# A change to a kernel

A Trainium2 kernel in raw Bass. Each change is traced through the code before it is run; then its result is given, and at the end why.

## The inputs

From the reference program:

~~~python
kernel_name = 'mk_dlrm_tower_d1_rec_r8_b0b5d6'
~~~

The reference program's inputs, by name, type and shape:

~~~text
dense_ctx: float32 [2048, 16]
ids: int32 [2048, 27]
tbl_0: float32 [1250, 128]
tbl_1: float32 [125000, 128]
tbl_2: float32 [12500, 128]
tbl_3: float32 [1000, 128]
tbl_4: float32 [1250, 128]
tbl_5: float32 [1000, 128]
tbl_6: float32 [1250, 128]
tbl_7: float32 [1250, 128]
tbl_8: float32 [1250, 128]
tbl_9: float32 [1250, 128]
tbl_10: float32 [12500, 128]
tbl_11: float32 [1250, 128]
tbl_12: float32 [1250, 128]
tbl_13: float32 [1250, 128]
tbl_14: float32 [12500, 128]
tbl_15: float32 [12500, 128]
tbl_16: float32 [12500, 128]
tbl_17: float32 [1000, 128]
tbl_18: float32 [12500, 128]
tbl_19: float32 [12500, 128]
tbl_20: float32 [1250, 128]
tbl_21: float32 [1000, 128]
tbl_22: float32 [12500, 128]
tbl_23: float32 [1250, 128]
tbl_24: float32 [1000, 128]
tbl_25: float32 [1250, 128]
tbl_26: float32 [1250, 128]
W_top1: float32 [367, 512]
b_top1: float32 [512]
W_top2: float32 [512, 256]
b_top2: float32 [256]
W_top3: float32 [256, 1]
~~~

## The kernel

This version passes the check below. Lines that stand in the diff are not repeated here, as marked.

~~~python
from contextlib import ExitStack
import numpy as np
import concourse.bass as bass
from concourse import mybir
F32 = mybir.dt.float32
F32R = mybir.dt.float32r
I32 = mybir.dt.int32
U32 = mybir.dt.uint32
ALU = mybir.AluOpType
ACT = mybir.ActivationFunctionType
P = 128
BATCH = 2048
FEATURES = 27
DIM = 128
DENSE = 16
# ... lines 16 to 70 stand in the diff
LOW_SLOTS = -(-(HIGH - 1) // STRIPS)
SLOTS = LOW_SLOTS + CHUNKS
K2 = HIDDEN1 // P
M2 = HIDDEN2 // P
MOVES = HIGH - 1
def place(i):
    strip = (i - 1) % STRIPS
    return strip, SLOTS - len(range(strip, PAIR_COLS, STRIPS)) + (i - 1) // STRIPS
def homes():
    filled = {i: i for i in range(HIGH, FEATURES)}
    found = {}
    def put(name, n, high):
        strip, slot = place(high)
        found[name] = strip, slot - LOW_SLOTS, filled[high]
        filled[high] += n
    put(0, DENSE, STRIP - DENSE)
    for low in reversed(range(1, HIGH)):
        put(low, low, min(filled, key=lambda i: (filled[i], i)))
    assert all(PAIR_COLS <= n <= STRIP for n in filled.values())
    return found
HOMES = homes()
ALL_LOWS = list(range(1, HIGH)) + [0]
def lows_of(chunk):
    return [low for low in ALL_LOWS if HOMES[low][1] == chunk]
LAST_ORDER = [2, 1, 0]
POOL_LAST_0, SP_LAST_0 = lows_of(0)[:2], lows_of(0)[2:]
def contraction_rows():
    def pair(i, j):
        hi, lo = max(ORDER[i], ORDER[j]), min(ORDER[i], ORDER[j])
        return hi * (hi - 1) // 2 + lo
    rows = [None] * (CHUNKS * P)
    for i in range(1, FEATURES):
        if i < HIGH:
            strip, chunk, first = HOMES[i]
        else:
            strip, chunk, first = place(i)[0], place(i)[1] - LOW_SLOTS, 0
        at = chunk * P + STRIP * strip + first
        rows[at:at + i] = [pair(i, j) for j in range(i)]
    strip, chunk, first = HOMES[0]
    at = chunk * P + STRIP * strip + first
# ... lines 111 to 117 stand in the diff
        def sb(name, shape, dtype=F32):
            return ctx.enter_context(nc.sbuf_tensor(name, shape, dtype))
# ... lines 120 to 133 stand in the diff
        w2_sb = sb("w2_sb", [P, K2, HIDDEN2])
        vectors = sb("vectors", [P, K2 + 2 * M2])
        b1_sb, b2_sb, w3_sb = vectors[:, 0:K2], vectors[:, K2:K2 + M2], vectors[:, K2 + M2:K2 + 2 * M2]
        y_row = sb("y_row", [1, COLS])
        work = sb("work", [P, max(SLOTS + K2 + M2, (RAW_SLOTS - 1) * MAX_CHUNKS * DIM // COLS), COLS])
        pair_cols = work[:, 0:SLOTS, :]
        low_cols, zt = work[:, 0:LOW_SLOTS, :], work[:, LOW_SLOTS:SLOTS, :]
        h1, h2 = work[:, SLOTS:SLOTS + K2, :], work[:, SLOTS + K2:SLOTS + K2 + M2, :]
        work_flat = work[:, :, :].rearrange("p a b -> p (a b)")
        raw = [work_flat[:, s * MAX_CHUNKS * DIM:(s + 1) * MAX_CHUNKS * DIM] for s in range(RAW_SLOTS - 1)]
        raw.append(w1_sb[:, :, :].rearrange("p a b -> p (a b)"))
        fill_ps = [ctx.enter_context(nc.psum_tensor(f"fill_ps{i}", [P, 512], F32)) for i in range(FILL_RING)]
        pair_ps = [ctx.enter_context(nc.psum_tensor(f"pair_ps{i}", [P, 512], F32)) for i in range(2)]
        mlp_ps = [ctx.enter_context(nc.psum_tensor(f"mlp_ps{i}", [P, 512], F32)) for i in range(2)]
# ... lines 148 to 165 stand in the diff
        pair_moved_v = sem("pair_moved_v")
        pair_moved_a = sem("pair_moved_a")
        zt_clear = sem("zt_clear")
        z_in = sem("z_in")
        z_last_in = [sem(f"z_last_in{c}") for c in range(CHUNKS)]
        dense_in = sem("dense_in")
        w_in = sem("w_in")
        h1_full = sem("h1_full")
        h1_done = sem("h1_done")
        h2_full = sem("h2_full")
        h2_done = sem("h2_done")
        y_full = sem("y_full")
# ... lines 178 to 233 stand in the diff
                at = bank // TILE_BANKS * P + s * STRIP + bank % TILE_BANKS * BANK_ROWS
                for q in range(STRIPS):
                    last = copy(pair_cols[STRIP * q:STRIP * q + PAIR_COLS, place(q + 1)[1]:, at:at + BANK_ROWS],
                                frm[:, q::STRIPS, :])
# ... lines 238 to 334 stand in the diff
                                                start=(c == 0), stop=(c == CHUNKS - 1))
# ... lines 336 to 535 stand in the diff
    nc = bacc.Bacc("TRN2", target_bir_lowering=False, num_devices=1)
    arrays = {}
    def dram(name, array):
        array = np.ascontiguousarray(array)
        arrays[name] = array
        return nc.dram_tensor(name, array.shape, mybir.dt.from_np(array.dtype), kind="ExternalInput").ap()
    def by_tile(columns):
# ... lines 543 to 556 stand in the diff
    for row, source in enumerate(contraction_rows()):
        if source is not None:
            w1_np[row] = inputs["W_top1"][source]
    w1 = dram("w1_d", w1_np)
    w2 = dram("w2_d", inputs["W_top2"])
    vectors = dram("vectors_d", np.concatenate(
        [np.asarray(inputs[name]).reshape(-1, P).T for name in ("b_top1", "b_top2", "W_top3")], axis=1))
    out = nc.dram_tensor("out_d", (1, BATCH), F32, kind="ExternalOutput").ap()
    build(nc, ids, ids_hot, tables, dense, w1, w2, vectors, out)
    result = run_bass_kernel_spmd(nc, [arrays], core_ids=[0])
    return np.ascontiguousarray(result.results[0]["out_d"].reshape(TILES, P).T).reshape(BATCH, 1)
~~~

## The check

Each version is built for the chip and then run in the instruction-level simulator with its race detector on. The run must end, and the outputs must be finite and agree with the reference within bounds. A version can fail by a data race, a semaphore race, a deadlock, NaN or inf, wrong values, a read of memory that it has not written, or a refusal by the build. The simulator fills memory that was never written with NaN and refuses most reads of bytes that still belong to an earlier tile. The race detector takes semaphore waits and drains, with what follows from them, as order. Queue order serves between TensorE's matmuls and transposes, except in the row-tile case below; on another engine it does not order a compute instruction's write after an earlier compute instruction's read, whatever the distance. It also counts as data races, when nothing orders them, two engines on one PSUM bank and 32-partition quadrant, reads included; two matmuls from different row tiles of one tiling mode into one bank and quadrant; and two Pool instructions in which different Q7 cores both read or both write the same 16 partitions, the cores being counted from each operand's start partition. A wait on an engine's compute instruction covers its earlier compute instructions. Most reads of SBUF or PSUM bytes last written under another tensor's name are refused, padding included.

## Change 1, to the kernel above

~~~diff
--- before.py
+++ after.py
@@ -16,55 +16,76 @@
 VOCAB = [1250, 125000, 12500, 1000, 1250, 1000, 1250, 1250, 1250, 1250, 12500, 1250, 1250, 1250,
          12500, 12500, 12500, 1000, 12500, 12500, 1250, 1000, 12500, 1250, 1000, 1250, 1250]
 HIDDEN1, HIDDEN2 = 512, 256
-N_HOT = 9
-EARLY_HOT = (9, 9)
-LATE_HOT = (8, 9)
-HOT = sorted(range(FEATURES), key=lambda f: (VOCAB[f], f))[:N_HOT]
-N_SWING = N_HOT - min(EARLY_HOT + LATE_HOT)
-COLD = [f for f in range(FEATURES) if f not in HOT] + HOT[N_HOT - N_SWING:]
-N_COLD = len(COLD)
-ORDER = COLD + HOT[:N_HOT - N_SWING]
-HOT_ROWS = P
-HOT_CHUNKS = [-(-VOCAB[f] // HOT_ROWS) for f in HOT]
-MAX_CHUNKS = max(HOT_CHUNKS)
-CHUNK_AT = [sum(HOT_CHUNKS[:k]) for k in range(N_HOT)]
-ALL_CHUNKS = sum(HOT_CHUNKS)
+N_HOT = [10] * 8
+MOST_HOT, LEAST_HOT = max(N_HOT), min(N_HOT)
+HOT = sorted(range(FEATURES), key=lambda f: (VOCAB[f], f))[:MOST_HOT]
+COLD = [f for f in range(FEATURES) if f not in HOT] + HOT[LEAST_HOT:]
+ORDER = COLD + HOT[:LEAST_HOT]
+MOST_COLD = FEATURES - LEAST_HOT
+CHUNKS_OF = [-(-VOCAB[f] // P) for f in HOT]
+CHUNK_AT = [sum(CHUNKS_OF[:k]) for k in range(MOST_HOT)]
+ALL_CHUNKS = sum(CHUNKS_OF)
+MAX_CHUNKS = max(CHUNKS_OF)
+WIDTHS = sorted(set(CHUNKS_OF))
 TILES = BATCH // P
 GROUP_TILES = 2
 COLS = GROUP_TILES * P
 GROUPS = TILES // GROUP_TILES
-HOT_RING = 3
 STRIPS = 4
 STRIP = P // STRIPS
 PAIR_COLS = FEATURES - 1
 BANK_ROWS = 16
 PAIR_BANKS = COLS // (STRIPS * BANK_ROWS)
 TILE_BANKS = PAIR_BANKS // GROUP_TILES
-TILE_FILLS = [(c, min(4, N_COLD - c)) for c in range(0, N_COLD, 4)]
-HOT_FILLS = [(k, min(2, N_HOT - k)) for k in range(0, N_HOT, 2)]
-N_TF, N_HF = len(TILE_FILLS), len(HOT_FILLS)
 FILL_RING = 4
+IDS_RING = 6
+ONE_HOT_RING = 20
 RAW_SLOTS = 4
-def cold_count(n_hot):
-    return FEATURES - n_hot
-def tile_fills(n_hot):
-    return [(c, min(n, cold_count(n_hot) - c)) for c, n in TILE_FILLS]
-def hot_fills(n_hot):
-    return HOT_FILLS[:-(-n_hot // 2)]
-def fills(n_hot):
-    return GROUP_TILES * N_TF + len(hot_fills(n_hot))
-def order(first, last, n_hot):
-    hot = [("hot", j) for j in range(len(hot_fills(n_hot)))]
-    if first:
-        return (hot[:3] + [("tile", 0)] + hot[3:]
-                + [("pairs", 0), ("pairs", 1), ("tile", 1), ("pairs", 2), ("pairs", 3)])
-    start = (hot[:4] + [("tile", 0)] + hot[4:]
-             + [("layer", 1), ("pairs", 0), ("layer", 2), ("tile", 1), ("pairs", 1)])
-    if last:
-        return start + [("pairs", 2), ("pairs", 3), ("layer", 3)]
-    return start + [("layer", 3), ("pairs", 2), ("pairs", 3)]
 WARM = 10
-AHEAD = 3
+def hot_fills(g):
+    return [(k, min(2, N_HOT[g] - k)) for k in range(0, N_HOT[g], 2)]
+def cold_fills(g):
+    n = FEATURES - N_HOT[g]
+    return [(c, min(4, n - c)) for c in range(0, n, 4)]
+def order():
+    steps = []
+    for g in range(GROUPS):
+        hot = [("hot", g, j) for j in range(len(hot_fills(g)))]
+        cold = [[("cold", g, t, j) for j in range(len(cold_fills(g)))] for t in range(GROUP_TILES)]
+        if g == 0:
+            steps += hot[:3] + cold[0] + hot[3:] + [("pairs", g, 0)] + cold[1][:2] + [("pairs", g, 1)] + cold[1][2:]
+        else:
+            b = g - 1
+            steps += [hot[0], ("pairs", b, 2), hot[1], ("pairs", b, 3), hot[2]] + cold[0][:2] + [hot[3]] + cold[0][2:4]
+            steps += hot[4:] + cold[0][4:] + [("layer1", b), ("pairs", g, 0)] + cold[1][:2]
+            steps += [("layer2", b, 0), ("pairs", g, 1)] + cold[1][2:] + [("layer2", b, 1), ("layer3", b)]
+    return steps + [("pairs", GROUPS - 1, 2), ("pairs", GROUPS - 1, 3)]
+STEPS = order()
+def numbered(*kinds):
+    return {step: n for n, step in enumerate(s for s in STEPS if s[0] in kinds)}
+FILL = numbered("hot", "cold")
+HOT_FILL = numbered("hot")
+COLD_FILL = numbered("cold")
+BANK = numbered("pairs")
+NEXT_HOT = {a: b for a, b in zip(list(HOT_FILL), list(HOT_FILL)[1:])}
+def halves(k):
+    n = CHUNKS_OF[k]
+    return (0, n // 2), (n // 2, n)
+def one_hot_parts():
+    found, chunk = {}, 0
+    for step in HOT_FILL:
+        k0, n = hot_fills(step[1])[step[2]]
+        for k in range(k0, k0 + n):
+            for half, (c0, c1) in enumerate(halves(k)):
+                found[step, k, half] = len(found), chunk
+                chunk += c1 - c0
+    return found
+PARTS = one_hot_parts()
+PART_ENDS = [first + halves(k)[half][1] - halves(k)[half][0] for (_, k, half), (_, first) in PARTS.items()]
+def parts_through(step):
+    return max(number for (s, _, _), (number, _) in PARTS.items() if s == step) + 1
+def parts_in_the_way(end):
+    return sum(1 for last in ([0] + PART_ENDS)[:-1] if last < end - ONE_HOT_RING)
 PAIRS = FEATURES * (FEATURES - 1) // 2
 CHUNKS = -(-(PAIRS + DENSE) // P)
 HIGH = FEATURES - STRIPS * CHUNKS
@@ -111,7 +132,7 @@
     rows[at:at + DENSE] = range(PAIRS, PAIRS + DENSE)
     return rows
 def wait_count(engine, semaphore, count):
-    if not isinstance(count, int) or count > 0:
+    if count > 0:
         engine.wait_ge(semaphore, count)
 def build(nc, ids, ids_hot, tables, dense, w1, w2, vectors_dram, out):
     with ExitStack() as ctx:
@@ -120,14 +141,13 @@
         def sem(name):
             return ctx.enter_context(nc.semaphore(name))
         ids_sb = sb("ids_sb", [P, TILES * FEATURES], I32)
-        index = sb("index", [P, 2, GROUP_TILES * FEATURES], I32)
-        rows = sb("rows", [P, GROUP_TILES, N_COLD, DIM])
-        hot_ids = sb("hot_ids", [P, 2, N_HOT, COLS], I32)
+        rows = sb("rows", [P, GROUP_TILES, MOST_COLD, DIM])
+        hot_ids = sb("hot_ids", [P, IDS_RING, 2 * COLS], I32)
         table_hi = sb("table_hi", [P, ALL_CHUNKS, DIM], F32R)
         table_lo = sb("table_lo", [P, ALL_CHUNKS, DIM], F32R)
-        one_hot = sb("one_hot", [P, HOT_RING, MAX_CHUNKS, COLS], F32R)
-        first_row_int = sb("first_row_int", [P, 2], I32)
-        first_row = sb("first_row", [P, 2])
+        one_hot = sb("one_hot", [P, ONE_HOT_RING, COLS], F32R)
+        chunk_row_int = sb("chunk_row_int", [P, sum(WIDTHS)], I32)
+        chunk_row = sb("chunk_row", [P, sum(WIDTHS)])
         ident = sb("ident", [P, P])
         et = sb("et", [P, COLS, FEATURES])
         w1_sb = sb("w1_sb", [P, CHUNKS, HIDDEN1])
@@ -148,18 +168,16 @@
         y_ps = mlp_ps[0][0:1, COLS:2 * COLS]
         first_ids_in = sem("first_ids_in")
         ids_in = sem("ids_in")
-        index_ok = sem("index_ok")
-        rows_in = [sem(f"rows_in{s}") for s in range(GROUP_TILES)]
-        gather_tick = sem("gather_tick")
-        hot_ids_in = [sem(f"hot_ids_in{k}") for k in range(2)]
+        rows_in = [[sem(f"rows_in{t}_{j}") for j in range(-(-MOST_COLD // 4))] for t in range(GROUP_TILES)]
+        hot_ids_in = [sem(f"hot_ids_in{s}") for s in range(IDS_RING)]
         raw_in = [sem(f"raw_in{s}") for s in range(RAW_SLOTS)]
         hi_made = sem("hi_made")
         lo_made = sem("lo_made")
         hot_made = sem("hot_made")
         hot_used = sem("hot_used")
         consts = sem("consts")
-        first_row_ok = sem("first_row_ok")
-        hot_ids_local = sem("hot_ids_local")
+        ident_ok = sem("ident_ok")
+        chunk_row_ok = sem("chunk_row_ok")
         cold_full = sem("cold_full")
         fill_moved = sem("fill_moved")
         pair_full = sem("pair_full")
@@ -178,56 +196,36 @@
         y_done = sem("y_done")
         stored = sem("stored")
         N_W = 3
+        LAST = GROUPS - 1
         block = ctx.enter_context(nc.Block())
-        def periods(engine, period, peeled=1):
-            period(0, 0)
-            period(0, 1)
-            with engine.Fori(1, GROUPS // 2 - peeled) as turn:
-                period(turn, 0)
-                period(turn, 1)
-            for turn in range(GROUPS // 2 - peeled, GROUPS // 2):
-                period(turn, 0)
-                period(turn, 1)
-        def complete_zt(engine, i, at, lows, landed):
-            engine.wait_ge(pair_moved_v, (i + 1) * PAIR_BANKS)
-            engine.wait_ge(pair_moved_a, (i + 1) * PAIR_BANKS)
+        def complete_zt(engine, g, lows, landed):
+            engine.wait_ge(pair_moved_v, (g + 1) * PAIR_BANKS)
+            engine.wait_ge(pair_moved_a, (g + 1) * PAIR_BANKS)
             for low in lows:
                 strip, chunk, first = HOMES[low]
                 row = STRIP * strip + first
                 if low == 0:
-                    engine.dma_start(zt[row:row + DENSE, chunk, :], dense[:, bass.ds(at, COLS)]).then_inc(dense_in, 16)
+                    engine.dma_start(zt[row:row + DENSE, chunk, :],
+                                     dense[:, g * COLS:(g + 1) * COLS]).then_inc(dense_in, 16)
                 else:
                     from_row, slot = STRIP * place(low)[0], place(low)[1]
                     engine.dma_start(zt[row:row + low, chunk, :],
                                      low_cols[from_row:from_row + low, slot, :]).then_inc(landed, 16)
-        def steps(turn, h):
-            n = 0
-            for kind, j in order(is_first(turn, h), is_last(2 * turn + h), n_hot(turn, h)):
-                yield (kind, j), n
-                n += {"hot": 1, "tile": N_TF}.get(kind, 0)
-        def is_last(i):
-            return isinstance(i, int) and i == GROUPS - 1
-        def is_first(turn, h):
-            return isinstance(turn, int) and turn == 0 and h == 0
-        def n_hot(turn, h):
-            return (EARLY_HOT if isinstance(turn, int) and turn == 0 else LATE_HOT)[h]
-        def before(turn, h, count):
-            early, late = [count(n) for n in EARLY_HOT], [count(n) for n in LATE_HOT]
-            if isinstance(turn, int) and turn == 0:
-                return sum(early[:h])
-            return turn * sum(late) + (sum(early) - sum(late) + sum(late[:h]))
-        def looked_up(n):
-            return n
+        def gathered(g, t, j):
+            return 16 * sum(cold_fills(i)[j][1] for i in range(g + 1) if j < len(cold_fills(i)))
         def mlp_psum(m):
             return mlp_ps[m // 2][:, (m % 2) * COLS:(m % 2 + 1) * COLS]
         def raw_table(k):
-            return raw[k % RAW_SLOTS][0:HOT_ROWS, 0:HOT_CHUNKS[k] * DIM].rearrange("p (c d) -> p c d", d=DIM)
-        def load_hot_ids(engine, i, h):
-            engine.dma_start(hot_ids[0:HOT_ROWS, h, :, :],
-                             ids_hot[:, bass.ds(i * COLS, COLS)].partition_broadcast(HOT_ROWS)
-                             ).then_inc(hot_ids_in[h], 16)
-        def move_pairs(engine, i, bank, strips, moved, copy):
-            engine.wait_ge(pair_full, i * PAIR_BANKS + bank + 1)
+            return raw[k % RAW_SLOTS][:, 0:CHUNKS_OF[k] * DIM].rearrange("p (c d) -> p c d", d=DIM)
+        def load_hot_ids(engine, step):
+            _, g, j = step
+            k0, n = hot_fills(g)[j]
+            slot = HOT_FILL[step] % IDS_RING
+            engine.dma_start(hot_ids[:, slot, 0:n * COLS],
+                             ids_hot[g, k0 * COLS:(k0 + n) * COLS].partition_broadcast(P)
+                             ).then_inc(hot_ids_in[slot], 16)
+        def move_pairs(engine, g, bank, strips, moved, copy):
+            engine.wait_ge(pair_full, BANK["pairs", g, bank] + 1)
             for s in strips:
                 frm = pair_ps[bank % 2][STRIP * s:STRIP * s + PAIR_COLS, 0:BANK_ROWS * PAIR_COLS].rearrange(
                     "p (r g) -> p g r", r=BANK_ROWS)
@@ -238,97 +236,114 @@
             last.then_inc(moved, 1)
         @block.sync
         def _(sp):
+            def load_table(k):
+                wait_count(sp, lo_made, k - RAW_SLOTS + 1)
+                sp.dma_start(raw[k % RAW_SLOTS][:, 0:CHUNKS_OF[k] * DIM],
+                             tables[HOT[k]].rearrange("(p c) d -> p (c d)", p=P)).then_inc(raw_in[k % RAW_SLOTS], 16)
             sp.dma_start(ids_sb[:, 0:FEATURES], ids[:, 0:FEATURES]).then_inc(first_ids_in, 16)
+            for k in range(3):
+                load_table(k)
             sp.dma_start(ids_sb[:, FEATURES:], ids[:, FEATURES:]).then_inc(ids_in, 16)
-            for k, f in enumerate(HOT):
-                wait_count(sp, lo_made, k - RAW_SLOTS + 1)
-                sp.dma_start(raw[k % RAW_SLOTS][0:HOT_ROWS, 0:HOT_CHUNKS[k] * DIM],
-                             tables[f].rearrange("(p c) d -> p (c d)", p=HOT_ROWS)).then_inc(raw_in[k % RAW_SLOTS], 16)
-            def period(turn, h):
-                i = 2 * turn + h
-                at, last_at = i * COLS, i * COLS - COLS
-                if not isinstance(turn, int):
-                    at, last_at = sp.snap(at), sp.snap(last_at)
-                if is_last(i):
-                    complete_zt(sp, i, at, lows_of(2), z_last_in[2])
-                    complete_zt(sp, i, at, SP_LAST_0, z_in)
-                    store(i - 1, last_at)
-                else:
-                    if not is_first(turn, h):
-                        store(i - 1, last_at)
-                    complete_zt(sp, i, at, ALL_LOWS, z_in)
-            def store(i, at):
-                sp.wait_ge(y_done, i + 1)
-                sp.dma_start(out[0:1, bass.ds(at, COLS)], y_row[0:1, :]).then_inc(stored, 16)
-            periods(sp, period)
-            store(GROUPS - 1, (GROUPS - 1) * COLS)
+            for k in range(3, MOST_HOT):
+                load_table(k)
+            def store(g):
+                sp.wait_ge(y_done, g + 1)
+                sp.dma_start(out[0:1, g * COLS:(g + 1) * COLS], y_row[0:1, :]).then_inc(stored, 16)
+            fills = list(HOT_FILL)
+            for step in STEPS:
+                if step[0] == "hot" and HOT_FILL[step] + IDS_RING < len(fills):
+                    sp.wait_ge(hot_made, parts_through(step))
+                    load_hot_ids(sp, fills[HOT_FILL[step] + IDS_RING])
+                elif step[0] == "pairs" and step[2] == PAIR_BANKS - 1 and step[1] < LAST:
+                    complete_zt(sp, step[1], ALL_LOWS, z_in)
+                elif step[0] == "layer3":
+                    store(step[1])
+            complete_zt(sp, LAST, lows_of(2), z_last_in[2])
+            complete_zt(sp, LAST, SP_LAST_0, z_in)
+            store(LAST)
             sp.wait_ge(stored, 16 * GROUPS)
         @block.gpsimd
         def _(pool):
-            nc.gpsimd.memset(ident[:, :], 0.0).then_inc(consts, 1)
-            for n, chunks in enumerate((min(HOT_CHUNKS), MAX_CHUNKS)):
-                nc.gpsimd.iota(first_row_int[:, n:n + 1], pattern=[[0, 1]], base=0,
-                               channel_multiplier=chunks).then_inc(consts, 1)
-            pool.wait_ge(consts, 3)
+            at = 0
+            for width in WIDTHS:
+                nc.gpsimd.iota(chunk_row_int[:, at:at + width], pattern=[[1, width]], base=0,
+                               channel_multiplier=width).then_inc(consts, 1)
+                at += width
+            nc.gpsimd.memset(ident[:, :], 0.0).then_inc(ident_ok, 1)
+            pool.wait_ge(ident_ok, 1)
             nc.gpsimd.affine_select(out=ident[:, :], in_=ident[:, :], compare_op=ALU.not_equal, fill=1.0, base=0,
-                                    pattern=[[-1, P]], channel_multiplier=1).then_inc(consts, 1)
+                                    pattern=[[-1, P]], channel_multiplier=1).then_inc(ident_ok, 1)
             pool.wait_ge(first_ids_in, 16)
-            def period(turn, h):
+            for g in range(GROUPS):
                 for t in range(GROUP_TILES):
-                    i = 2 * turn + h
-                    tile = i * GROUP_TILES + t
-                    if isinstance(tile, int) and tile == 1:
+                    tile = g * GROUP_TILES + t
+                    if tile == 1:
                         pool.wait_ge(ids_in, 16)
-                    if not is_first(turn, h):
-                        pool.wait_ge(cold_full, (i - 1) * (GROUP_TILES * N_TF) + (t + 1) * N_TF)
-                    if isinstance(turn, int):
-                        numbers = ids_sb[:, tile * FEATURES:(tile + 1) * FEATURES]
-                    else:
-                        if t == 0:
-                            pool.wait_ge(index_ok, i - 1)
-                        pool.sem_inc(gather_tick, 1)
-                        numbers = index[:, h, t * FEATURES:(t + 1) * FEATURES]
-                    for c, f in enumerate(COLD[:cold_count(n_hot(turn, h))]):
-                        nc.gpsimd.indirect_dma_start(
-                            out=rows[:, t, c, :], out_offset=None, in_=tables[f],
-                            in_offset=bass.IndirectOffsetOnAxis(ap=numbers[:, f:f + 1].bitcast(U32), axis=0),
-                        ).then_inc(rows_in[t], 16)
-            periods(pool, period, peeled=0)
-            complete_zt(pool, GROUPS - 1, (GROUPS - 1) * COLS, lows_of(1), z_last_in[1])
-            complete_zt(pool, GROUPS - 1, (GROUPS - 1) * COLS, POOL_LAST_0, z_last_in[0])
+                    for j, (c0, n) in enumerate(cold_fills(g)):
+                        if g > 0:
+                            freed = ("cold", g - 1, t, min(j, len(cold_fills(g - 1)) - 1))
+                            pool.wait_ge(cold_full, COLD_FILL[freed] + 1)
+                        for c in range(c0, c0 + n):
+                            f = COLD[c]
+                            nc.gpsimd.indirect_dma_start(
+                                out=rows[:, t, c, :], out_offset=None, in_=tables[f],
+                                in_offset=bass.IndirectOffsetOnAxis(
+                                    ap=ids_sb[:, tile * FEATURES + f:tile * FEATURES + f + 1].bitcast(U32), axis=0),
+                            ).then_inc(rows_in[t][j], 16)
+            complete_zt(pool, LAST, lows_of(1), z_last_in[1])
+            complete_zt(pool, LAST, POOL_LAST_0, z_last_in[0])
         @block.tensor
         def _(pe):
-            def fill_bank(turn, h, n):
-                wait_count(pe, fill_moved, before(turn, h, fills) + max(n + 1 - FILL_RING, 0))
+            def fill_bank(step):
+                n = FILL[step]
+                wait_count(pe, fill_moved, n + 1 - FILL_RING)
                 return fill_ps[n % FILL_RING]
-            def transpose_tile(turn, h, n0, t):
-                landed = before(turn, h, lambda n: 16 * cold_count(n)) + 16 * cold_count(n_hot(turn, h))
-                pe.wait_ge(rows_in[t], landed)
-                for j, (c0, n) in enumerate(tile_fills(n_hot(turn, h))):
-                    bank = fill_bank(turn, h, n0 + j)
-                    for c in range(n):
-                        last = nc.tensor.transpose(bank[:, c * P:(c + 1) * P], rows[:, t, c0 + c, :], ident[:, :])
-                    last.then_inc(cold_full, 1)
-            def look_up(turn, h, n0, j):
-                k0, n = HOT_FILLS[j]
-                bank = fill_bank(turn, h, n0)
+            def transposes(step):
+                _, g, t, j = step
+                c0, n = cold_fills(g)[j]
+                pe.wait_ge(rows_in[t][j], gathered(g, t, j))
+                bank = fill_bank(step)
+                for c in range(n):
+                    last = nc.tensor.transpose(bank[:, c * P:(c + 1) * P], rows[:, t, c0 + c, :], ident[:, :])
+                last.then_inc(cold_full, 1)
+            def look_up(step):
+                _, g, j = step
+                k0, n = hot_fills(g)[j]
+                bank = fill_bank(step)
                 for k in range(k0, k0 + n):
-                    if is_first(turn, h):
+                    if all(N_HOT[i] <= k for i in range(g)):
                         pe.wait_ge(hi_made, k + 1)
                         pe.wait_ge(lo_made, k + 1)
-                    pe.wait_ge(hot_made, before(turn, h, looked_up) + k + 1)
                     to = bank[:, (k - k0) * COLS:(k - k0 + 1) * COLS]
-                    for c in range(HOT_CHUNKS[k]):
-                        hot = one_hot[0:HOT_ROWS, k % HOT_RING, c, :]
-                        nc.tensor.matmul(to, table_hi[0:HOT_ROWS, CHUNK_AT[k] + c, :], hot,
-                                         start=(c == 0), stop=False)
-                        last = nc.tensor.matmul(to, table_lo[0:HOT_ROWS, CHUNK_AT[k] + c, :], hot,
-                                                start=False, stop=(c == HOT_CHUNKS[k] - 1))
-                    last.then_inc(hot_used, 1)
-            def layer1(i):
-                pe.wait_ge(z_in, (i + 1) * (16 * MOVES))
-                pe.wait_ge(dense_in, (i + 1) * 16)
-                wait_count(pe, y_done, i)
+                    for half, (c0, c1) in enumerate(halves(k)):
+                        part, first = PARTS[step, k, half]
+                        pe.wait_ge(hot_made, part + 1)
+                        for c in range(c0, c1):
+                            hot = one_hot[:, (first + c - c0) % ONE_HOT_RING, :]
+                            nc.tensor.matmul(to, table_hi[:, CHUNK_AT[k] + c, :], hot, start=(c == 0), stop=False)
+                            last = nc.tensor.matmul(to, table_lo[:, CHUNK_AT[k] + c, :], hot,
+                                                    start=False, stop=(c == CHUNKS_OF[k] - 1))
+                        last.then_inc(hot_used, 1)
+            def row_pairs(step):
+                _, g, bank = step
+                t = bank // TILE_BANKS
+                if bank % TILE_BANKS == 0:
+                    pe.wait_ge(fill_moved, FILL["cold", g, t, len(cold_fills(g)) - 1] + 1)
+                wait_count(pe, pair_moved_v, BANK[step] - 1)
+                wait_count(pe, pair_moved_a, BANK[step] - 1)
+                for r in range(BANK_ROWS):
+                    for s in range(STRIPS):
+                        row = t * P + s * STRIP + bank % TILE_BANKS * BANK_ROWS + r
+                        last = nc.tensor.matmul(
+                            pair_ps[bank % 2][32 * s:32 * s + PAIR_COLS, r * PAIR_COLS:(r + 1) * PAIR_COLS],
+                            et[:, row, 0:FEATURES - 1], et[:, row, 1:FEATURES], start=True, stop=True)
+                last.then_inc(pair_full, 1)
+            def layer1(g):
+                if g == 0:
+                    pe.wait_ge(w_in, 16 * N_W)
+                pe.wait_ge(z_in, (g + 1) * (16 * MOVES))
+                pe.wait_ge(dense_in, (g + 1) * 16)
+                wait_count(pe, y_done, g)
                 for m in range(K2):
                     for c in range(CHUNKS):
                         last = nc.tensor.matmul(mlp_psum(m), w1_sb[:, c, m * P:(m + 1) * P], zt[:, c, :],
@@ -336,200 +351,183 @@
                     if m % 2 == 1:
                         last.then_inc(h1_full, 1)
             def layer1_last():
+                pe.wait_ge(fill_moved, len(FILL))
                 for c in LAST_ORDER:
                     pe.wait_ge(z_last_in[c], 16 * len(lows_of(c) if c else POOL_LAST_0))
                     if c == 0:
-                        pe.wait_ge(z_in, (GROUPS - 1) * (16 * MOVES) + 16 * (len(SP_LAST_0) - 1))
+                        pe.wait_ge(z_in, LAST * (16 * MOVES) + 16 * (len(SP_LAST_0) - 1))
                         pe.wait_ge(dense_in, 16 * GROUPS)
                     for m in range(K2):
                         last = nc.tensor.matmul(fill_ps[m][:, 0:COLS], w1_sb[:, c, m * P:(m + 1) * P], zt[:, c, :],
                                                 start=(c == LAST_ORDER[0]), stop=(c == LAST_ORDER[-1]))
                         if c == LAST_ORDER[-1]:
                             last.then_inc(h1_full, 1)
-            def layer2(i):
-                for m in range(M2):
-                    for c in range(K2):
-                        if m == 0:
-                            done = c if is_last(i) else max(c, 1)
-                            pe.wait_ge(h1_done, i * K2 + done + 1)
-                        last = nc.tensor.matmul(mlp_ps[m][:, 0:COLS], w2_sb[:, c, m * P:(m + 1) * P], h1[:, c, :],
-                                                start=(c == 0), stop=(c == K2 - 1))
-                    last.then_inc(h2_full, 1)
-            def layer3(i):
+            def layer2(g, m):
+                for c in range(K2):
+                    if m == 0:
+                        done = c if g == LAST else max(c, 1)
+                        pe.wait_ge(h1_done, g * K2 + done + 1)
+                    last = nc.tensor.matmul(mlp_ps[m][:, 0:COLS], w2_sb[:, c, m * P:(m + 1) * P], h1[:, c, :],
+                                            start=(c == 0), stop=(c == K2 - 1))
+                last.then_inc(h2_full, 1)
+            def layer3(g):
                 for c in range(M2):
-                    pe.wait_ge(h2_done, i * M2 + c + 1)
+                    pe.wait_ge(h2_done, g * M2 + c + 1)
                     last = nc.tensor.matmul(y_ps, w3_sb[:, c:c + 1], h2[:, c, :],
                                             start=(c == 0), stop=(c == M2 - 1))
                 last.then_inc(y_full, 1)
-            def row_pairs(turn, h, bank):
-                i = 2 * turn + h
-                all_moved = before(turn, h, fills) + fills(n_hot(turn, h))
-                pe.wait_ge(fill_moved, all_moved - (N_TF if bank < TILE_BANKS else 0))
-                wait_count(pe, pair_moved_v, i * PAIR_BANKS + bank - 1)
-                wait_count(pe, pair_moved_a, i * PAIR_BANKS + bank - 1)
-                for r in range(BANK_ROWS):
-                    for s in range(STRIPS):
-                        row = bank // TILE_BANKS * P + s * STRIP + bank % TILE_BANKS * BANK_ROWS + r
-                        last = nc.tensor.matmul(
-                            pair_ps[bank % 2][32 * s:32 * s + PAIR_COLS, r * PAIR_COLS:(r + 1) * PAIR_COLS],
-                            et[:, row, 0:FEATURES - 1], et[:, row, 1:FEATURES], start=True, stop=True)
-                last.then_inc(pair_full, 1)
-            def period(turn, h):
-                i = 2 * turn + h
-                for (kind, j), n0 in steps(turn, h):
-                    if kind == "hot":
-                        look_up(turn, h, n0, j)
-                    elif kind == "tile":
-                        transpose_tile(turn, h, n0, j)
-                    elif kind == "pairs":
-                        row_pairs(turn, h, j)
-                    else:
-                        (layer1, layer2, layer3)[j - 1](i - 1)
-                if is_first(turn, h):
-                    pe.wait_ge(w_in, 16 * N_W)
-            pe.wait_ge(consts, 4)
-            periods(pe, period)
+            pe.wait_ge(ident_ok, 2)
+            for step in STEPS:
+                if step[0] == "hot":
+                    look_up(step)
+                elif step[0] == "cold":
+                    transposes(step)
+                elif step[0] == "pairs":
+                    row_pairs(step)
+                elif step[0] == "layer1":
+                    layer1(step[1])
+                elif step[0] == "layer2":
+                    layer2(step[1], step[2])
+                else:
+                    layer3(step[1])
             for _ in range(WARM):
                 nc.tensor.matmul(mlp_ps[1][:, 0:COLS], w2_sb[:, 0, 0:P], h1[:, 0, :], start=True, stop=True)
             layer1_last()
-            pe.wait_ge(y_done, GROUPS - 1)
-            layer2(GROUPS - 1)
-            layer3(GROUPS - 1)
+            pe.wait_ge(y_done, LAST)
+            for m in range(M2):
+                layer2(LAST, m)
+            layer3(LAST)
         @block.scalar
         def _(act):
-            load_hot_ids(act, 0, 0)
+            for step in list(HOT_FILL)[:IDS_RING]:
+                load_hot_ids(act, step)
             def load_weights():
-                act.wait_ge(lo_made, N_HOT)
+                act.wait_ge(lo_made, MOST_HOT)
                 act.dma_start(w1_sb[:, :, :], w1.rearrange("(c p) n -> p c n", p=P)).then_inc(w_in, 16)
                 act.dma_start(w2_sb[:, :, :], w2.rearrange("(c p) n -> p c n", p=P)).then_inc(w_in, 16)
                 act.dma_start(vectors[:, :], vectors_dram).then_inc(w_in, 16)
             def make_high(k):
                 act.wait_ge(raw_in[k % RAW_SLOTS], 16 * (k // RAW_SLOTS + 1))
-                nc.scalar.copy(table_hi[0:HOT_ROWS, CHUNK_AT[k]:CHUNK_AT[k] + HOT_CHUNKS[k], :],
+                nc.scalar.copy(table_hi[:, CHUNK_AT[k]:CHUNK_AT[k] + CHUNKS_OF[k], :],
                                raw_table(k)).then_inc(hi_made, 1)
-            def move_tile(turn, h, n0, t):
-                for j, (c0, n) in enumerate(tile_fills(n_hot(turn, h))):
-                    act.wait_ge(cold_full, (2 * turn + h) * (GROUP_TILES * N_TF) + t * N_TF + j + 1)
-                    nc.scalar.copy(et[:, t * P:(t + 1) * P, c0:c0 + n].rearrange("p r f -> p f r"),
-                                   fill_ps[(n0 + j) % FILL_RING][:, 0:n * P].rearrange("p (f r) -> p f r", f=n)
-                                   ).then_inc(fill_moved, 1)
-            def move_hot(turn, h, n0, j):
-                k0, n = HOT_FILLS[j]
+            def move_cold(step):
+                _, g, t, j = step
+                c0, n = cold_fills(g)[j]
+                act.wait_ge(cold_full, COLD_FILL[step] + 1)
+                nc.scalar.copy(et[:, t * P:(t + 1) * P, c0:c0 + n].rearrange("p r f -> p f r"),
+                               fill_ps[FILL[step] % FILL_RING][:, 0:n * P].rearrange("p (f r) -> p f r", f=n)
+                               ).then_inc(fill_moved, 1)
+            def move_hot(step):
+                _, g, j = step
+                k0, n = hot_fills(g)[j]
                 slot = ORDER.index(HOT[k0])
-                act.wait_ge(hot_used, before(turn, h, looked_up) + k0 + n)
+                if j == 0:
+                    wait_count(act, pair_full, g * PAIR_BANKS)
+                act.wait_ge(hot_used, parts_through(step))
                 nc.scalar.copy(et[:, :, slot:slot + n].rearrange("p r f -> p f r"),
-                               fill_ps[n0 % FILL_RING][:, 0:n * COLS].rearrange("p (f r) -> p f r", f=n)
+                               fill_ps[FILL[step] % FILL_RING][:, 0:n * COLS].rearrange("p (f r) -> p f r", f=n)
                                ).then_inc(fill_moved, 1)
-            def relu1(i):
-                last = is_last(i)
-                for m in range(K2):
-                    act.wait_ge(h1_full, i * (K2 // 2) + (m if last else m // 2) + 1)
-                    nc.scalar.activation(h1[:, m, :], fill_ps[m][:, 0:COLS] if last else mlp_psum(m), ACT.Relu,
-                                         bias=b1_sb[:, m:m + 1]).then_inc(h1_done, 1)
-            def relu2(i):
-                for m in range(M2):
-                    act.wait_ge(h2_full, i * M2 + m + 1)
-                    nc.scalar.activation(h2[:, m, :], mlp_ps[m][:, 0:COLS], ACT.Relu,
-                                         bias=b2_sb[:, m:m + 1]).then_inc(h2_done, 1)
-            def period(turn, h):
-                i = 2 * turn + h
-                wait_count(act, hot_made, before(turn, h, looked_up))
-                if not is_last(i):
-                    load_hot_ids(act, i + 1, 1 - h)
-                for (kind, j), n0 in steps(turn, h):
-                    if kind == "hot":
-                        if is_first(turn, h):
-                            for k in range(2 * j + 3, min(2 * j + 5, N_HOT)):
-                                make_high(k)
-                        move_hot(turn, h, n0, j)
-                        if is_first(turn, h) and j == N_HF - 1:
-                            load_weights()
-                    elif kind == "tile":
-                        move_tile(turn, h, n0, j)
-                    elif kind == "pairs":
-                        if j == 0 and is_first(turn, h):
-                            act.wait_ge(zt_clear, 1)
-                        if j == 0:
-                            wait_count(act, z_in, i * (16 * MOVES))
-                        move_pairs(act, i, j, (2, 3), pair_moved_a, nc.scalar.copy)
-                    elif j < 3:
-                        (relu1, relu2)[j - 1](i - 1)
-                if is_first(turn, h):
-                    act.wait_ge(w_in, 16 * N_W)
-            for k in range(3):
+            def relu1(g, m):
+                last = g == LAST
+                act.wait_ge(h1_full, g * (K2 // 2) + (m if last else m // 2) + 1)
+                nc.scalar.activation(h1[:, m, :], fill_ps[m][:, 0:COLS] if last else mlp_psum(m), ACT.Relu,
+                                     bias=b1_sb[:, m:m + 1]).then_inc(h1_done, 1)
+            def relu2(g, m):
+                act.wait_ge(h2_full, g * M2 + m + 1)
+                nc.scalar.activation(h2[:, m, :], mlp_ps[m][:, 0:COLS], ACT.Relu,
+                                     bias=b2_sb[:, m:m + 1]).then_inc(h2_done, 1)
+            def pairs(step):
+                _, g, bank = step
+                if bank == 0:
+                    if g == 0:
+                        act.wait_ge(zt_clear, 1)
+                    wait_count(act, z_in, g * (16 * MOVES))
+                move_pairs(act, g, bank, (2, 3), pair_moved_a, nc.scalar.copy)
+            early = []
+            for k in range(4):
                 make_high(k)
-            periods(act, period)
-            relu1(GROUPS - 1)
-            relu2(GROUPS - 1)
+            for step in STEPS:
+                if step[0] == "hot":
+                    if step[1] == 0:
+                        for k in range(2 * step[2] + 4, min(2 * step[2] + 6, MOST_HOT)):
+                            make_high(k)
+                    if step[1] > 0 and step[2] < 2:
+                        early.append(step)
+                        continue
+                    move_hot(step)
+                    if step == ("hot", 0, len(hot_fills(0)) - 1):
+                        load_weights()
+                elif step[0] == "cold":
+                    move_cold(step)
+                elif step[0] == "pairs":
+                    pairs(step)
+                    if step[2] == PAIR_BANKS - 1:
+                        for filled in early:
+                            move_hot(filled)
+                        early = []
+                elif step[0] == "layer1":
+                    if step[1] == 0:
+                        act.wait_ge(w_in, 16 * N_W)
+                    for m in range(K2):
+                        relu1(step[1], m)
+                elif step[0] == "layer2":
+                    relu2(step[1], step[2])
+            for m in range(K2):
+                relu1(LAST, m)
+            for m in range(M2):
+                relu2(LAST, m)
         @block.vector
         def _(dve):
-            dve.wait_ge(consts, 3)
-            dve.wait_ge(ids_in, 16)
-            nc.vector.tensor_copy(first_row[:, :], first_row_int[:, :]).then_inc(first_row_ok, 1)
-            dve.wait_ge(first_row_ok, 1)
+            dve.wait_ge(consts, len(WIDTHS))
+            nc.vector.tensor_copy(chunk_row[:, :], chunk_row_int[:, :]).then_inc(chunk_row_ok, 1)
+            dve.wait_ge(chunk_row_ok, 1)
             def make_low(k):
-                c0, c1 = CHUNK_AT[k], CHUNK_AT[k] + HOT_CHUNKS[k]
+                c0, c1 = CHUNK_AT[k], CHUNK_AT[k] + CHUNKS_OF[k]
                 dve.wait_ge(raw_in[k % RAW_SLOTS], 16 * (k // RAW_SLOTS + 1))
                 dve.wait_ge(hi_made, k + 1)
-                nc.vector.tensor_tensor(table_lo[0:HOT_ROWS, c0:c1, :], raw_table(k),
-                                        table_hi[0:HOT_ROWS, c0:c1, :].bitcast(F32), ALU.subtract
-                                        ).then_inc(lo_made, 1)
-            def localise_hot_ids(i, h):
-                dve.wait_ge(hot_ids_in[h], (i - h) * 8 + 16)
-                k = HOT_CHUNKS.count(min(HOT_CHUNKS))
-                for n, (k0, k1) in enumerate(((0, k), (k, N_HOT))):
-                    ids = hot_ids[0:HOT_ROWS, h, k0:k1, :]
-                    nc.vector.tensor_scalar(ids.bitcast(F32), ids, first_row[0:HOT_ROWS, n:n + 1], None, ALU.subtract
-                                            ).then_inc(hot_ids_local, 1)
-                dve.wait_ge(hot_ids_local, 2 * (i + 1))
-            def make_one_hot(made_before, last_n, h, k):
-                if k >= HOT_RING:
-                    dve.wait_ge(hot_used, made_before + k + 1 - HOT_RING)
-                elif last_n:
-                    user = max(m for m in range(last_n) if m % HOT_RING == k)
-                    dve.wait_ge(hot_used, made_before - last_n + user + 1)
-                for c in range(HOT_CHUNKS[k]):
-                    last = nc.vector.tensor_scalar(one_hot[0:HOT_ROWS, k % HOT_RING, c, :],
-                                                   hot_ids[0:HOT_ROWS, h, k, :].bitcast(F32),
-                                                   float(c), None, ALU.is_equal)
-                last.then_inc(hot_made, 1)
-            def output(i):
-                dve.wait_ge(y_full, i + 1)
+                nc.vector.tensor_tensor(table_lo[:, c0:c1, :], raw_table(k), table_hi[:, c0:c1, :].bitcast(F32),
+                                        ALU.subtract).then_inc(lo_made, 1)
+            def make_one_hots(step, k):
+                slot = HOT_FILL[step] % IDS_RING
+                k0 = hot_fills(step[1])[step[2]][0]
+                at = sum(WIDTHS[:WIDTHS.index(CHUNKS_OF[k])])
+                dve.wait_ge(hot_ids_in[slot], 16 * (HOT_FILL[step] // IDS_RING + 1))
+                for half, (c0, c1) in enumerate(halves(k)):
+                    part, first = PARTS[step, k, half]
+                    wait_count(dve, hot_used, parts_in_the_way(first + c1 - c0))
+                    for c in range(c0, c1):
+                        last = nc.vector.tensor_scalar(one_hot[:, (first + c - c0) % ONE_HOT_RING, :],
+                                                       hot_ids[:, slot, (k - k0) * COLS:(k - k0 + 1) * COLS],
+                                                       chunk_row[:, at + c:at + c + 1], None, ALU.is_equal)
+                    last.then_inc(hot_made, 1)
+            def output(g):
+                dve.wait_ge(y_full, g + 1)
+                wait_count(dve, stored, 16 * g)
                 nc.vector.tensor_copy(y_row[0:1, :], y_ps).then_inc(y_done, 1)
-            def period(turn, h):
-                i = 2 * turn + h
-                n = n_hot(turn, h)
-                made_before = before(turn, h, looked_up)
-                if is_first(turn, h):
-                    localise_hot_ids(i, h)
-                    for k in range(AHEAD):
-                        make_one_hot(0, 0, h, k)
+            def tables_of(step):
+                k0, n = hot_fills(step[1])[step[2]]
+                return range(k0, k0 + n)
+            for step in HOT_FILL:
+                if step[1] == 0:
+                    for k in tables_of(step):
                         make_low(k)
-                if not is_first(turn, h) and not is_last(i):
-                    nc.vector.tensor_copy(index[:, 1 - h, :],
-                                          ids_sb[:, bass.ds((i + 1) * (GROUP_TILES * FEATURES), GROUP_TILES * FEATURES)]
-                                          ).then_inc(index_ok, 1)
-                for k in range(AHEAD, n):
-                    if is_first(turn, h):
-                        make_low(k)
-                    make_one_hot(made_before, None, h, k)
-                if is_first(turn, h):
-                    dve.wait_ge(lo_made, N_HOT)
-                    nc.vector.memset(zt, 0.0).then_inc(zt_clear, 1)
-                    dve.wait_ge(zt_clear, 1)
-                if not is_last(i):
-                    localise_hot_ids(i + 1, 1 - h)
-                    for k in range(AHEAD):
-                        make_one_hot(made_before + n, n, 1 - h, k)
-                wait_count(dve, z_in, i * (16 * MOVES))
-                for bank in range(PAIR_BANKS):
-                    move_pairs(dve, i, bank, (0, 1), pair_moved_v, nc.vector.tensor_copy)
-                    if bank == (PAIR_BANKS - 1 if is_last(i) else 1) and not is_first(turn, h):
-                        output(i - 1)
-                if not is_first(turn, h):
-                    dve.wait_ge(stored, i * 16)
-            periods(dve, period)
-            output(GROUPS - 1)
+                        make_one_hots(step, k)
+            dve.wait_ge(lo_made, MOST_HOT)
+            nc.vector.memset(zt, 0.0).then_inc(zt_clear, 1)
+            dve.wait_ge(zt_clear, 1)
+            for step in STEPS:
+                if step[0] == "hot" and NEXT_HOT.get(step, ("hot", 0, 0))[1] > 0:
+                    following = NEXT_HOT[step]
+                    for k in tables_of(following):
+                        make_one_hots(following, k)
+                elif step[0] == "pairs":
+                    _, g, bank = step
+                    if bank == 0:
+                        wait_count(dve, z_in, g * (16 * MOVES))
+                    move_pairs(dve, g, bank, (0, 1), pair_moved_v, nc.vector.tensor_copy)
+                elif step[0] == "layer3":
+                    output(step[1])
+            output(LAST)
 def kernel(**inputs):
     import concourse.bacc as bacc
     from concourse.bass_utils import run_bass_kernel_spmd
@@ -543,14 +541,14 @@
         n = columns.shape[1]
         return columns.reshape(P, TILES, n).transpose(2, 1, 0).reshape(n, BATCH)
     ids_np = np.asarray(inputs["ids"])
-    hot_np = by_tile(ids_np[:, HOT])
+    hot_np = by_tile(ids_np[:, HOT]).reshape(MOST_HOT, GROUPS, COLS).transpose(1, 0, 2).reshape(GROUPS, MOST_HOT * COLS)
     ids = dram("ids_d", ids_np.reshape(P, TILES * FEATURES))
     ids_hot = dram("ids_hot_d", hot_np)
     tables = []
     for f in range(FEATURES):
         rows = np.asarray(inputs[f"tbl_{f}"])
         if f in HOT:
-            rows = np.concatenate([rows, np.zeros((-len(rows) % HOT_ROWS, DIM), rows.dtype)])
+            rows = np.concatenate([rows, np.zeros((-len(rows) % P, DIM), rows.dtype)])
         tables.append(dram(f"tbl_{f}_d", rows))
     dense = dram("dense_d", by_tile(np.asarray(inputs["dense_ctx"])))
     w1_np = np.zeros((CHUNKS * P, HIDDEN1), np.float32)
~~~

### Trace

1. The diff in order.
 - Constants: `N_HOT = [10] * 8`, rings `IDS_RING = 6` and `ONE_HOT_RING = 20`, and a static `STEPS` list with the numberings `FILL`, `HOT_FILL`, `COLD_FILL`, `BANK` and `PARTS`.
 - Buffers: `index` goes, `hot_ids` becomes 6 slots, `one_hot` 20 chunks, and `first_row` becomes `chunk_row`.
 - Semaphores: `rows_in` per tile and fill, `hot_ids_in` per slot, `ident_ok`, `chunk_row_ok`.
 - All five engine bodies are rewritten, all but Pool's as loops over `STEPS`; the registers and `Fori` go.
 - Host: `ids_hot` becomes (8, 2560).

2. Constants. The five vocabularies of 1000 give 8 chunks and the next five of 1250 give 10, so `CHUNKS_OF` is [8]*5+[10]*5, 90 chunks in all, and `WIDTHS` is [8, 10]. `COLD` holds 17 features and `ORDER` is those 17 followed by the 10 hot ones. Thus `et` slots 0–16 are cold, and hot table k is at 17+k. There are 5 hot fills and 5 cold fills per tile (4, 4, 4, 4, 1). `PAIR_BANKS` is 4 and `TILE_BANKS` 2.

3. Space in bytes per partition: ids 1728, rows 17408, hot_ids 12288, two tables 92160, one_hot 20480, chunk rows 144, ident 512, et 27648, w1 6144, w2 4096, vectors 32, y 1024, work 15360. The sum is 199024, against about 212992 usable. It fits.

4. Lookup values. `iota` with pattern `[[1, width]]` and multiplier `width` gives p*width+c, and the table load `"(p c) d -> p (c d)"` puts row p*width+c at chunk c. The padded tables have 1024 or 1280 rows, matching. `tensor_scalar` takes int32 data with an fp32 `[P,1]` scalar, as the removed `localise_hot_ids` did; the values are far below 2^24. DVE waits `consts` 2 and then `chunk_row_ok` before the first read.

5. Raw slots. `load_table(4)` waits `lo_made` 1, and `make_low(0)` itself waited `hi_made` 1, so both readers of slot 0 are done. `memset(zt)` follows `lo_made >= 10`, ACT's first pair move waits `zt_clear`, and `w1` (raw slot 3) is loaded after `lo_made` 10. Closed.

6. ids ring. SP waits `hot_made >= parts_through(step)` before refilling that step's slot; each slot has its own semaphore, and the second load's count is 32. DVE has passed the first wait before its `hot_made` increments. For one_hot, part ends run 4, 8, 12, 16, 20, 24: the part ending at 24 needs parts whose end is at least 4 used. `parts_in_the_way(24)` counts previous ends (0, 4, 8...) below 4, giving 1, which is part 0. The count is right.

7. Group 0's order: `steps += hot[:3] + cold[0] + hot[3:] + [("pairs", g, 0)] + ...`. `FILL` is therefore hot0=0, hot1=1, hot2=2, tile-0 cold fills 3–7, hot3=8, hot4=9, and then pairs 0; tile-1 cold fills are 10–14. What does the first pair bank wait for?

8. In `row_pairs(("pairs", 0, 0))` the wait is `pe.wait_ge(fill_moved, FILL["cold", g, t, len(cold_fills(g)) - 1] + 1)`, which is 7+1 = 8. Its matmuls read `et[:, row, 0:FEATURES - 1]` and `et[:, row, 1:FEATURES]`, all 27 slots. Slots 23–24 come from `move_hot(hot3)`, the ninth increment, and slots 25–26 from hot4, the tenth. The removed version waited for every fill of the group minus tile 1's `N_TF`, which covered the hot fills wherever they stood.

9. Could another wait cover moves 8 and 9? PE's `fill_bank(8)` waits 5 and `fill_bank(9)` waits 6. The `BANK[step] - 1` waits are -1 for bank 0 and are skipped by `wait_count`. `hot_made`, `hi_made` and `lo_made` come from work that precedes these moves: DVE does not wait on `fill_moved`, and ACT's `make_high(8)` and `make_high(9)` sit in the hot2 step, before them. ACT's `early` list takes only `step[1] > 0`, so group 0's moves are in order and a count of 8 says exactly fills 0–7. Nothing orders ACT's copies of hot3 and hot4 before PE's reads.

10. Timing there. `move_hot(hot4)` starts only after `hot_used` reaches `parts_through`, raised by the last matmul of hot4. PE's next instructions are the pair matmuls, whose threshold of 8 was due from fill 7, a move ACT makes before either late one. PE's read of slots 25–26 thus runs against a copy that has barely begun or not begun; the bytes have no earlier writer, so NaN can be read too. Bank 1 adds no `fill_moved` wait, since `bank % TILE_BANKS` is 1. Bank 2 waits 15 and is covered.

11. Middle group, g=3: the order is hot0, pairs, hot1, pairs, hot2, two cold, hot3, two cold, hot4, the last cold of tile 0, layer1, pairs 0. Tile 0's last cold fill stands after every hot fill, so the same wait suffices. The last group has the same shape. The hole is in group 0 alone.

12. Deferred moves for g>0: ACT does pairs b2, pairs b3, then hot0, hot1, hot2, the same sequence as `FILL`. PE fills at most four banks ahead and does pairs b2 and b3 without needing the deferred moves. No cycle appears. Overwriting `et` is guarded by `wait_count(act, pair_full, g * PAIR_BANKS)` at hot0.

13. Gathers: for g>0 Pool waits `cold_full` of the same fill in the previous group; that fill's transposes waited the full `rows_in[t][j]` total, 64*g for a four-row fill. Each semaphore serves one fill, so later fills cannot supply its count.

14. MLP banks: before the last group `layer2(g, 0)` waits `h1_done` 2 or more past the group, covering both halves of bank 0; `layer3` waits `h2_done`. `y_row` is guarded by `wait_count(dve, stored, 16 * g)`. DVE's `zt` writes of group g follow `pair_full`, raised after layer1 of g-1 on PE. These hold.

15. Weighing: the build and the waits should go through, with no semaphore mismatch or cycle found. The missing order in step 9 exists on every schedule, between ACT's writes of `et` slots 23–26 and PE's reads in group 0, banks 0 and 1. NaN from unwritten `et` is a consequence of the same early read. The forecast is a data race on `et`.

Verdict before the run: it fails with a data race (chance of passing: 4 in 100).

### Result

The version read memory that it had not written, or went out of bounds.

~~~text
RuntimeError: Attempt to read data for sbuf tensor et (id: 15) accessed memory that's partially uninitialized
~~~

## Trying a fix

Steps 8 to 10 found this fault. The uninitialized part of `et` in the message is likely slots 23–26, which `pairs` 0 of group 0 reads once `fill_moved` is 8, before moves nine and ten. The wait must also cover the group's last hot fill.

~~~diff
--- before.py
+++ after.py
@@ -329,5 +329,6 @@
                 t = bank // TILE_BANKS
                 if bank % TILE_BANKS == 0:
-                    pe.wait_ge(fill_moved, FILL["cold", g, t, len(cold_fills(g)) - 1] + 1)
+                    pe.wait_ge(fill_moved, max(FILL["cold", g, t, len(cold_fills(g)) - 1],
+                                               FILL["hot", g, len(hot_fills(g)) - 1]) + 1)
                 wait_count(pe, pair_moved_v, BANK[step] - 1)
                 wait_count(pe, pair_moved_a, BANK[step] - 1)
~~~

In group 0 the first pair bank now waits for 10 moves, so all 27 slots of tile 0 are written; bank 1 follows it on PE. Every other threshold is unchanged. ACT makes both late moves before it needs any pair bank, and their lookups precede the wait on PE, so no cycle arises. No space is added. The remaining risk is a later fault that the early stop hid; the recount of rings and semaphores finds none. Chance of passing: 88 in 100.

The patched version passed the check.

The pass confirms that `pairs` 0 of group 0 lacked an order after ACT's last two hot moves; the patched version was not run on a chip. The patch cures the fault. It gives up only the overlap of group 0's first pair banks with those two moves, whose data they need; the waits of later groups keep their values. The rest of the change stays.

## Why change 1 failed

The rule that decides the case is the check's: a matmul's read of memory that the version has not written ends the run. In group 0 the late hot slots have no earlier writer.

Before the change the replaced kernel waited for `all_moved - (N_TF if bank < TILE_BANKS else 0)`, in group 0 15 - 5 = 10, which took in every hot fill wherever it stood. Group 0 already had the last two hot fills after tile 0's fills; the change lowered the threshold to 8.

A chip's result could be wrong as well (not run): the Trainium skill's architecture page says the engines run in parallel and only semaphores order them, so PE could multiply stale bytes.

The trace in hindsight. Steps 7 to 10 found the real cause with correct counts; the class chosen in step 15 was wrong. It called the unwritten read a mere consequence: "NaN from unwritten `et` is a consequence of the same early read." Step 10 already held the deciding fact: "the bytes have no earlier writer". PE's wait asks only for the eighth move, and hot4's copy must follow both ACT's move of hot3 and hot4's last matmul, the instruction just before bank 0's on PE, so slots 25–26 are very likely unwritten when bank 0 starts. Step 10 also weakened this to "NaN can be read", though the message shows a refusal. The missing order is real as well, but the run does not show whether the race detector would report it, since the read ended the simulation.

Step 6 misstates one rule: the one-hot part ending at 24 needs only the part ending at 4 to have been used, not every part whose end is "at least 4"; its count of 1 is right. The other counts recheck: 199024 bytes, waits 5 and 6 for the two late fills, and bank 2's 15.

To carry over. When fills are reordered, or the threshold of a consumer's wait on their counter is rewritten, compare that threshold with the highest number among all fills it reads, in the first group too. If the missed bytes have no earlier writer and the read very likely starts before their write, as here, weigh the unwritten read ahead of the race.
